# A change to a kernel

A Trainium2 kernel in raw Bass. Each change is traced through the code before it is run; then its result is given, and at the end why.

## The inputs

From the reference program:

~~~python
kernel_name = 'mk_hybrid_d1_jaxref_r8_95f911'
~~~

The reference program's inputs, by name, type and shape:

~~~text
L0_attn_a_x: float32 [2, 1024, 128]
L0_attn_a_W_kv_down: float32 [128, 128]
L0_attn_a_W_k_up: float32 [128, 128]
L0_attn_a_W_v_up: float32 [128, 128]
L0_attn_a_W_q: float32 [128, 128]
L0_attn_a_W_q_rope: float32 [128, 32]
L0_attn_a_W_k_rope: float32 [128, 32]
L0_attn_a_W_o: float32 [128, 128]
L0_attn_b_qkv_weights: float32 [128, 384]
L0_ffn_router_w: float32 [8, 128]
L0_ffn_w1: float32 [8, 128, 512]
L0_ffn_b1: float32 [8, 512]
L0_ffn_w2: float32 [8, 512, 128]
L0_ffn_b2: float32 [8, 128]
~~~

## The kernel

This version passes the check below. Parts that the changes do not touch are left out, as marked.

~~~python
from contextlib import ExitStack
import concourse.bass as bass
import numpy as np
from concourse import mybir
ALU = mybir.AluOpType
ACT = mybir.ActivationFunctionType
AX = mybir.AxisListType
F32 = mybir.dt.float32
BF16 = mybir.dt.bfloat16
I32 = mybir.dt.int32
F32R = mybir.dt.float32r
P = 128
B, T, D = 2, 1024, 128
NT = B * T // P
NH, HD, DR = 16, 8, 32
CH = 512
NCH = B * T // CH
# ... lines 18 to 20 left out
CAPACITY = max(1, int(T * 2.0 / NE) + 1)
EPS = 1e-5
GUESS = float(0x5F3759DF)
GH = 4
NG = NH // GH
GROUPS = B * NG
VW = 32
QSLOT, KSLOT = (0, 0, 1), (0, 1, 0)
NBUF = 3
WAYS, STRIP = 4, 64
KB, MB = len(QSLOT) * HD, STRIP - 1
R2 = len(QSLOT) * DR
M0 = R2 + len(QSLOT) * HD
NEG = -1.0e30
QT = T // P
# ... lines 36 to 71 left out
TURN = [(j, len(PIECES[c])) for j, (n, c) in enumerate(HALVES)]
# ... lines 73 to 159 left out
def rope_new(n):
    return n < NBUF or n // NG != (n - NBUF) // NG
def rope_load(n):
    return rope_new(n) and n % NG == 0
# ... lines 164 to 173 left out
    for semaphore in semaphores:
        engine.nop().then_inc(semaphore, 1)
def constants(nc, ctx, m, a):
    sem = lambda name: ctx.enter_context(nc.semaphore(name))
    made, loaded = sem("c_made"), sem("c_loaded")
    turned = sem("c_turned")
    with ExitStack() as local:
# ... lines 181 to 186 left out
        with nc.Block() as block:
# ... lines 188 to 209 left out
            def _(act):
# ... lines 211 to 214 left out
                for i, src in enumerate((a["W_q_rope"], a["W_k_rope"])):
                    act.dma_start(m.w_rope[:, i, 0, :], src).then_inc(m.weights_in, 16)
                    act.dma_start(m.w_rope[:, i, 1, :].rearrange("p (s r) -> p s r", s=2)[:, 0, :],
                                  src[:, DR // 2:DR]).then_inc(m.weights_in, 16)
                    act.dma_start(m.w_rope[:, i, 1, :].rearrange("p (s r) -> p s r", s=2)[:, 1, :],
                                  src[:, 0:DR // 2]).then_inc(m.weights_in, 16)
# ... lines 221 to 261 left out
def chunk_norm_vector(dve, m, s, c):
    for t in chunk_tiles(c):
        dve.tensor_scalar(m.xn[:, t, :], m.x[:, t, :], m.mv[:, t, 0:1], m.sc[:, 2, t:t + 1],
                          ALU.subtract, ALU.mult).then_inc(s.xn_by_vector, 1)
def chunk_join(dve, m, s, c):
    rows = slice(c * TPC, (c + 1) * TPC)
    s.link(dve, dve.tensor_tensor(m.x[:, rows, :], m.x[:, rows, :], m.attn[:, rows, :], ALU.add))
class NormSemaphores:
    def __init__(self, sem, by_vector):
        self.chain, self.scaled = sem("norm"), sem("scaled")
        self.xn_by_act, self.xn_by_vector = sem("xn_by_act"), sem("xn_by_vector")
        self.by_vector = by_vector
        self.by_act = [c for c in range(NCH) if c not in by_vector]
        self.count = 0
    def mark(self, instruction):
        instruction.then_inc(self.chain, 1)
        self.count += 1
        return self.count
    def link(self, dve, instruction):
        dve.wait_ge(self.chain, self.mark(instruction))
    def wait_xn(self, pe, t):
        c, i = divmod(t, TPC)
        if c in self.by_vector:
            pe.wait_ge(self.xn_by_vector, self.by_vector.index(c) * TPC + i + 1)
        else:
            pe.wait_ge(self.xn_by_act, self.by_act.index(c) * TPC + i + 1)
class Memory:
    pass
IDLE = {"project": {"a": 0, "b": 36}, "attend": {"a": 34, "b": 10}, "piece": 2, "sum": 8, "turn": [(24, 0, 8, 0), (4, 4, 22, 0)],
        "logits": [(4, 4, 3, 3), (4, 4, 3, 3)]}
def keep_busy(pe, m, to, count):
    for _ in range(count):
        pe.matmul(to.rearrange("p (a w) -> p a w", a=2), m.ident_b[:, :], m.mask_s[:, :, :], start=True, stop=True,
                  skip_group_check=True)
def load_group(eng, m, kind, n, loaded, sides="kq"):
    if kind == "b":
        for side, t in ((side, {"k": m.k2, "q": m.q2}[side][n % WAYS]) for side in sides):
            for h in range(GH):
                at = h % 2 * STRIP
                eng.dma_start(t[at:at + KB, h // 2, :].bitcast(F32),
                              m.scratch[side][n, :, :, h * T:(h + 1) * T].rearrange("s d t -> (s d) t")
                              ).then_inc(loaded[n % WAYS], 16)
        return
    for side, t in ((side, {"k": m.k2, "q": m.q2}[side][n % NBUF]) for side in sides):
        if n and rope_load(n):
            eng.dma_start(t[0:R2, 0, :].bitcast(F32),
                          m.scratch["r"][n // NG, "qk".index(side), :, :, :].rearrange("s d t -> (s d) t")
                          ).then_inc(loaded[n % NBUF], 16)
        eng.dma_start(t[R2:M0, :, :].bitcast(F32), m.scratch[side][n, :, :, :].rearrange("s d (h t) -> (s d) h t", h=GH)
                      ).then_inc(loaded[n % NBUF], 16)
class Stage:
    pass
def project_stage(nc, ctx, m, a, kind, sb, loaded):
    k = f"p{kind}"
    sem = lambda name: ctx.enter_context(nc.semaphore(f"{k}_{name}"))
    s = NormSemaphores(sem, [0])
    turned, xt_ready = sem("turned"), sem("xt_ready")
    mm, copied, split = sem("mm"), sem("copied"), sem("split")
    chain, first, ones_set = sem("chain"), sem("first"), sem("ones_set")
    stored_q, stored_k = ([sem(f"stored_{side}{b}") for b in range(B)] for side in "qk")
    latent = kind == "a"
    if latent:
        rope_in, tab_in = [sem(f"rope_in_{side}") for side in "qk"], sem("tab_in")
        fuse_mm, fused = sem("fuse_mm"), sem("fused")
    per = 3 if latent else 2
    xn_ps, one_ps, q_ps, k_ps, v_ps = m.banks[:, 0:2, :], m.banks[:, 2, :], m.banks[:, 3, :], m.banks[:, 4, :], m.banks[:, 5, :]
    q_hl, k_hl = m.q_hl, m.k_hl
    wq = sb("wq", [P, D], F32)
    if latent:
        wk, wv, wr, w_kv_t = (sb(f"w{n}", [P, D], F32) for n in ("k", "v", "r", "kv_t"))
        r_ps = [m.banks[:, 6 + i, :] for i in range(2)]
        rot_all, tab_all = sb("rot", [P, 2, CH], F32), sb("tab", [P, 2, T], F32R)
        turns, rot, tab = rot_all[:, 0, :], rot_all[0:2 * DR, 1, :], tab_all[:, 0, :].bitcast(F32)
        r_hl = m.q2[2][0:2 * DR, :, :].rearrange("p (i b) t -> p i (b t)", i=2)
    n_mm = 4 if latent else 3
    parts = len(KSLOT)
    stores_q = [len(QSLOT) * (NG - 1), len(QSLOT) * (NG + 1)]
    stored_r = sem("stored_r") if latent else None
    stores_k = [parts * (NG - 1), parts * (NG + 1)]
    as_rows = lambda w: w.rearrange("p (g d h) -> p g d h", g=NG, h=GH)
    by_row = lambda w: w.rearrange("p (g h d) -> p g d h", g=NG, h=GH)
    def k_dst(c, part):
        if latent:
            return k_hl[:, part, c * CH:(c + 1) * CH]
        b, s0, n = c * CH // T, (c * CH % T) // HD, CH // HD
        return k_hl[:, part, b * T:(b + 1) * T].rearrange("p (b s) -> p b s", b=HD)[:, :, s0:s0 + n]
    def k_src():
        return k_ps if latent else k_ps.rearrange("p (s b) -> p b s", b=HD)
    def vector(dve):
        link = chainer(dve, chain)
        link(dve.tensor_copy(as_rows(wq[:, :]), by_row(m.w_q[:, :] if latent else m.w_qkv[:, 0:D])))
        chunk_measure(dve, m, s, 0)
        chunk_measure(dve, m, s, 1)
        chunk_scale(dve, m, s, 0, 2)
        dve.wait_ge(s.scaled, 2)
        chunk_norm_vector(dve, m, s, 0)
        chunk_measure(dve, m, s, 2)
        chunk_measure(dve, m, s, 3)
        chunk_scale(dve, m, s, 2, 2)
        for c in range(NCH):
            tok = slice(c * CH, (c + 1) * CH)
            dve.wait_ge(first, 2 * c + 1)
            dve.tensor_tensor(q_hl[:, 1, tok], q_ps, q_hl[:, 0, tok].bitcast(F32), ALU.subtract
                              ).then_inc(split, 1)
            dve.wait_ge(first, 2 * c + 2)
            dve.tensor_tensor(k_dst(c, 1), k_src(), k_dst(c, 0).bitcast(F32), ALU.subtract).then_inc(split, 1)
            if latent:
                dve.wait_ge(mm, n_mm * c + 3)
                if c == 0:
                    dve.wait_ge(tab_in, 16)
                pos = slice(c * CH % T, c * CH % T + CH)
                link(dve.tensor_tensor(turns, r_ps[c % 2], tab[:, pos], ALU.mult))
                link(dve.tensor_tensor(rot, turns[0:2 * DR, :], turns[2 * DR:, :], ALU.add))
# ... lines 375 to 384 stand in the diff
            act.wait_ge(fuse_mm, 1)
            act.activation(w_kv_t[:, :], one_ps[:, 0:P], ACT.Copy).then_inc(fused, 1)
            for sw in range(2):
                act.activation(wr[:, 2 * sw * DR:(2 * sw + 1) * DR], m.w_rope[:, 0, sw, :], ACT.Copy).then_inc(fused, 1)
            act.wait_ge(fuse_mm, 2)
            act.activation(as_rows(wk[:, :]), by_row(one_ps[:, P:2 * P]), ACT.Copy).then_inc(fused, 1)
            act.activation(wv[:, :], one_ps[:, 2 * P:3 * P], ACT.Copy).then_inc(fused, 1)
            for sw in range(2):
                act.activation(wr[:, (2 * sw + 1) * DR:(2 * sw + 2) * DR], one_ps[:, 3 * P + sw * DR:3 * P + (sw + 1) * DR],
                               ACT.Copy).then_inc(fused, 1)
        def take(c):
            act.wait_ge(turned, c + 1)
            act.activation(m.xt[:, c * CH:(c + 1) * CH], xn_ps[:, c % 2, :], ACT.Copy).then_inc(xt_ready, 1)
        take(0)
        chunk_norm(act, m, s, 1, 2)
        for c in range(NCH):
            tok = slice(c * CH, (c + 1) * CH)
            base = n_mm * c
            act.wait_ge(mm, base + 1)
            act.activation(q_hl[:, 0, tok], q_ps, ACT.Copy).then_inc(first, 1)
            if c + 2 < NCH:
                chunk_norm(act, m, s, c + 2, 4)
            act.wait_ge(mm, base + 2)
# ... lines 408 to 416 stand in the diff
    def tensor(pe):
        def turn(c):
            for i in range(TPC):
                s.wait_xn(pe, c * TPC + i)
                if c >= 2 and i == 0:
                    pe.wait_ge(xt_ready, c - 1)
                last = pe.transpose(xn_ps[:, c % 2, i * P:(i + 1) * P], m.xn[:, c * TPC + i, :], m.ident[:, :])
            last.then_inc(turned, 1)
        if latent:
            pe.transpose(one_ps[:, 0:P], m.w_kv[:, :], m.ident[:, :]).then_inc(fuse_mm, 1)
            pe.wait_ge(fused, 1)
            for at, w in ((1, m.w_k), (2, m.w_v)):
                pe.matmul(one_ps[:, at * P:(at + 1) * P], w_kv_t[:, :], w[:, :], start=True, stop=True)
            pe.matmul(one_ps[:, 3 * P:3 * P + 2 * DR], w_kv_t[:, :], m.w_rope[:, 1, :, :].rearrange("p s r -> p (s r)"),
                      start=True, stop=True).then_inc(fuse_mm, 1)
        keep_busy(pe, m, one_ps[:, 0:2 * P], IDLE["project"][kind])
        turn(0)
        for c in range(NCH):
            tok = slice(c * CH, (c + 1) * CH)
            pe.wait_ge(xt_ready, c + 1)
            xt = m.xt[:, tok]
            if c:
                pe.wait_ge(split, per * (c - 1) + 1)
            if c == 0:
                pe.wait_ge(chain, 1)
                if latent:
                    pe.wait_ge(fused, 7)
            pe.matmul(q_ps, wq[:, :], xt,
                      start=True, stop=True).then_inc(mm, 1)
            if c + 1 < NCH:
                turn(c + 1)
            if c:
                pe.wait_ge(split, per * (c - 1) + 2)
            pe.matmul(k_ps, wk[:, :] if latent else m.w_qkv[:, D:2 * D], xt, start=True, stop=True).then_inc(mm, 1)
            if latent:
                if c >= 2:
                    pe.wait_ge(split, per * (c - 1))
                pe.matmul(r_ps[c % 2], wr[:, :], xt, start=True, stop=True).then_inc(mm, 1)
            if c:
                pe.wait_ge(copied, c)
            for i in range(TPC):
                last = pe.matmul(v_ps[:, i * P:(i + 1) * P], m.xt[:, c * CH + i * P:c * CH + (i + 1) * P],
                                 wv[:, :] if latent else m.w_qkv[:, 2 * D:3 * D], start=True, stop=True)
            last.then_inc(mm, 1)
    def gpsimd(pool):
        if latent:
            link = chainer(pool, ones_set)
            for par in range(2):
# ... lines 465 to 470 stand in the diff
            for q, k in zip(m.q2, m.k2):
                link(pool.memset(q[:, :, :].bitcast(F32), 0.0))
                link(pool.memset(k[:, :, :].bitcast(F32), 1.0))
    def store_q(sp, b, groups, done):
        for g in groups:
            for s, part in enumerate(QSLOT):
                sp.dma_start(m.scratch["q"][b * NG + g, s, :, :].rearrange("d (h t) -> (d h) t", h=GH),
                             q_hl[g * GH * HD:(g + 1) * GH * HD, part, b * T:(b + 1) * T].bitcast(F32)
                             ).then_inc(done, 16)
    def store_k(sp, b, groups, done):
        for g in groups:
            rows = k_hl[g * GH * HD:(g + 1) * GH * HD, :, b * T:(b + 1) * T].bitcast(F32)
            for s, part in enumerate(KSLOT):
                to = m.scratch["k"][b * NG + g, s, :, :]
                if latent:
                    sp.dma_start(to.rearrange("d (h t) -> (d h) t", h=GH), rows[:, part, :]).then_inc(done, 16)
                else:
                    sp.dma_start(to.rearrange("b (p s) -> p b s", p=GH * HD),
                                 rows[:, part, :].rearrange("p (b s) -> p b s", b=HD)).then_inc(done, 16)
    def store_r(sp, b, done):
        if latent:
            for s in range(len(QSLOT)):
                for i, part in enumerate((QSLOT[s], KSLOT[s])):
                    sp.dma_start(m.scratch["r"][b, i, s, :, :],
                                 r_hl[DR * i:DR * (i + 1), part, b * T:(b + 1) * T].bitcast(F32)).then_inc(done, 16)
    def sync(sp):
        if latent:
            for i, t in enumerate(m.k2):
                sp.dma_start(t[M0:M0 + 1, :, :].rearrange("o h (q t) -> o (h q) t", t=P).bitcast(F32), m.ones[0:GH * QT, :]
                             ).then_inc(loaded[i], 16)
        sp.wait_ge(split, per + 1)
# ... lines 502 to 511 stand in the diff
        sp.wait_ge(stored_k[1], 16 * len(KSLOT))
        load_group(sp, m, kind, 0, loaded, "k")
        store_q(sp, 0, range(1, NG), stored_q[0])
        if latent:
            sp.wait_ge(split, per * NCH)
            store_r(sp, 1, stored_r)
            store_q(sp, 1, range(NG // 2), stored_q[1])
    def first_keys(act):
        store_k(act, 0, range(1, NG), stored_k[0])
        if latent:
            store_q(act, 1, range(NG // 2, NG), stored_q[1])
    def second_group(sp):
        sp.wait_ge(stored_q[0], 16 * stores_q[0])
        sp.wait_ge(stored_k[0], 16 * stores_k[0])
        if not latent:
            sp.wait_ge(ones_set, 2 * WAYS)
        load_group(sp, m, kind, 1, loaded)
    def second_batch(sp):
        if not latent:
            sp.wait_ge(split, per * NCH)
            store_q(sp, 1, range(NG), stored_q[1])
        store_k(sp, 1, range(NG), stored_k[1])
    stage = Stage()
    stage.vector, stage.scalar, stage.tensor, stage.gpsimd, stage.sync = vector, scalar, tensor, gpsimd, sync
    stage.stored_q, stage.stores_q, stage.stored_k, stage.stores_k = stored_q, stores_q, stored_k, stores_k
    if latent:
        stage.free, stage.rope_in, stage.stored_r = (rot_all, tab_all), rope_in, stored_r
    stage.copied, stage.split, stage.splits = copied, split, per * NCH
    stage.first_keys, stage.second_group, stage.second_batch = first_keys, second_group, second_batch
    return stage
def attention_stage(nc, ctx, m, a, kind, sb, loaded, before, norm):
    k = f"t{kind}"
    latent = kind == "a"
    sem = lambda name: ctx.enter_context(nc.semaphore(f"{k}_{name}"))
    scale = float(1.0 / np.sqrt(HD + DR)) if latent else float(1.0 / np.sqrt(HD))
    NH2 = len(HALVES)
    RING = RINGS[kind]
    m_in = [sem(f"m_in{i}") for i in range(2)]
    v_ready = sem("v_ready")
    st_ready, exp_done, pv_done = sem("st_ready"), sem("exp_done"), sem("pv_done")
    ring_ready, ring_done = sem("ring_ready"), sem("ring_done")
    masked = sem("masked")
    if latent:
        rope_set, near_rope, far_rope = sem("rope_set"), sem("near_rope"), sem("far_rope")
    diagonal = lambda c, s: 4 * c <= SETS[c][s][0]
    masks_before = lambda i, s: GH * (3 * i + s - 4 * HALVES[i][1])
    m_joined, o_copied, o_chain = sem("m_joined"), sem("o_copied"), sem("o_chain")
    q2, k2, vg = m.q2, m.k2, m.vg
    if latent:
        pt = [t[:, i, :].rearrange("p (h w) -> p h w", h=GH).bitcast(F32) for t in (m.q_hl, m.k_hl) for i in range(2)]
    else:
        pt = [sb(f"pt_{i}", [P, GH, CH], F32) for i in range(NPT)]
    mearly = [sb(f"mearly_{i}", [P, GH, TPC], F32) for i in range(2)]
    mlate = [sb(f"mlate_{i}", [P, GH, 2 * TPC], F32) for i in range(2)]
    mjoin = [sb(f"mjoin_{i}", [P, GH, TPC], F32) for i in range(2)]
    mt = [sb(f"mt_{i}", [GH * TPC, P], F32R) for i in range(2)]
    ot = sb("ot", [P, CH], F32)
    rsum = [sb(f"rsum_{i}", [P, TPC, GH], F32) for i in range(2)]
    st = [m.banks[:, i, :] for i in range(NST)]
    mx = [m.banks[:, NST + 2 * i:NST + 2 * i + 2, :] for i in range(2)]
    o_ps = m.banks[:, 7, :]
    if latent:
        raw, parts = before.free
        raw_in, parts_out, parted, part_chain = [[sem(f"{n}{i}") for i in range(2)] for n in ("raw_in", "parts_out")] + [sem("parted"), sem("part_chain")]
    m_in_count = lambda j: 16 * GH * (j // 2 + 1)
    late = {j: sum(1 for n, c in HALVES[:j + 1] if c == 1) for j in range(NH2)}
    def head_rows(t, n, h, columns, with_max):
        if latent:
            return t[n % NBUF][0:M0 + with_max, h, columns]
        at = h % 2 * STRIP
        return t[n % WAYS][at:at + MB + with_max, h // 2, columns]
    def m_rows(eng, j, heads=range(GH)):
        n, c = HALVES[j]
        eng.wait_ge(ring_done, RING[TURN[j]] + 1)
        for h in heads:
            columns = slice(c * CH, (c + 1) * CH)
            at = h % 2 * STRIP + MB
            row = q2[n % NBUF][M0:M0 + 1, h, columns] if latent else q2[n % WAYS][at:at + 1, h // 2, columns]
            eng.dma_start(row.rearrange("o (q t) -> o q t", t=P).bitcast(F32),
# ... lines 591 to 594 left out
                     parts[:, w % 2, :].rearrange("p (i n) -> p i n", i=2).bitcast(F32)).then_inc(parts_out[w % 2], 16)
    def matrix_in(sp, w):
        e = w // 2
        to = raw[:, w % 2, :]
        if w % 2 == 0:
            sp.dma_start(to, a["w1"][e, :, :]).then_inc(raw_in[w % 2], 16)
        else:
            sp.dma_start(to.rearrange("p (j d) -> p j d", j=HB), a["w2"][e, :, :].rearrange("(j p) d -> p j d", p=P)
                         ).then_inc(raw_in[w % 2], 16)
    def sync(sp):
        m_rows(sp, 0, range(0, GH, 2))
        before.second_group(sp)
        if latent:
            before.second_batch(sp)
        for i, (n, c) in enumerate(HALVES):
            if i + 1 < NH2:
                m_rows(sp, i + 1)
            if i == 0 and latent:
                sp.wait_ge(before.stored_k[1], 16 * before.stores_k[1])
                load_group(sp, m, kind, 2, loaded)
                sp.wait_ge(before.stored_q[1], 16 * before.stores_q[1])
            if i == 0 and not latent:
                before.second_batch(sp)
                load_group(sp, m, kind, 2, loaded)
                load_group(sp, m, kind, 3, loaded)
                sp.wait_ge(before.stored_q[1], 16 * before.stores_q[1])
                sp.wait_ge(before.stored_k[1], 16 * before.stores_k[1])
            if i == LAST[n] and n + (NBUF if latent else WAYS) < GROUPS:
                sp.wait_ge(st_ready, UNIT0[i + 1])
                if latent and rope_load(n + NBUF):
                    sp.wait_ge(before.stored_r, 16 * 2 * len(QSLOT))
                load_group(sp, m, kind, n + (NBUF if latent else WAYS), loaded)
            if latent and i == 0:
                for w in range(2):
                    matrix_in(sp, w)
            if latent and c == 1:
                for w in range(2):
                    matrix_out(sp, 2 * n + w)
                for w in range(2 if n + 1 < NE else 0):
                    matrix_in(sp, 2 * (n + 1) + w)
        if latent:
            for i in range(2):
                sp.wait_ge(parts_out[i], 16 * NE)
    def gpsimd(pool):
        def spread_rope(n, side, h):
            all_t = q2 if side == "q" else k2
            source = all_t[(n if rope_load(n) else n // NG * NG) % NBUF]
            pool.tensor_copy(all_t[n % NBUF][0:R2, h, :], source[0:R2, 0, :]).then_inc(rope_set, 1)
        def copy_v(n):
            b, g = n // NG, n % NG
            pool.wait_ge(before.copied, NCH // B * (b + 1))
            if n >= 2:
                pool.wait_ge(pv_done, SET0[LAST[n - 2] + 1])
            pool.tensor_copy(vg[n % 2][:, :, :, 0:HD],
                             m.v[:, b * QT:(b + 1) * QT, g * GH * HD:(g + 1) * GH * HD]
                             .rearrange("p t (h d) -> p t h d", h=GH)).then_inc(v_ready, 1)
        def mask(i, s, h):
            n, c = HALVES[i]
            pool.wait_ge(exp_done, UNIT0[i] + s * GH + h + 1)
            block = pt[(SET0[i] + s) % NPT][:, h, :]
            if len(SETS[c][s]) == 2:
                both = block.rearrange("p (a w) -> p a w", a=4)[:, 0:4:3, :]
                pool.affine_select(out=both, in_=both, compare_op=ALU.is_ge, fill=0.0, base=0,
                                   pattern=[[0, 2], [1, P]], channel_multiplier=-1).then_inc(masked, 1)
            else:
                pool.affine_select(out=block[:, 0:P], in_=block[:, 0:P], compare_op=ALU.is_ge, fill=0.0, base=0,
                                   pattern=[[1, P]], channel_multiplier=-1).then_inc(masked, 1)
        def part(w):
            high, low = (parts[:, w % 2, i * HID:(i + 1) * HID] for i in range(2))
            pool.wait_ge(raw_in[w % 2], 16 * (w // 2 + 1))
            if w >= 2:
                pool.wait_ge(parts_out[w % 2], 16 * (w // 2))
            pool.tensor_copy(high, raw[:, w % 2, :]).then_inc(part_chain, 1)
# ... lines 668 to 679 stand in the diff
                for h in range(GH):
                    spread_rope(n, "k", h)
                    spread_rope(n, "q", h)
                if n == 1:
                    copy_v(1)
        else:
            copy_v(1)
        for i, (n, c) in enumerate(HALVES):
            new = {LAST[g] + 1: g + NBUF for g in range(GROUPS - NBUF)}.get(i, 0) if latent else 0
            heads = range(GH - rope_copies(new), GH)
            if new and heads:
                if rope_load(new):
                    pool.wait_ge(loaded[new % NBUF], 16 * loads_of(kind, new))
                else:
                    pool.wait_ge(st_ready, UNIT0[LAST[new - NBUF] + 1])
                for h in heads:
                    spread_rope(new, "k", h)
            if latent and c == 1:
                for w in range(2):
                    part(2 * n + w)
            for s in range(4 * c, 4 * c + 3):
                for h in range(GH):
                    mask(i, s, h)
                for h in heads:
                    if min(GH - 1 - h, 2) == s - 4 * c:
                        spread_rope(new, "q", h)
            if i == LAST[n] and n + 2 < GROUPS:
                copy_v(n + 2)
    def tensor(pe):
        def slot(key):
            at = RING[key]
            if at >= 2:
                pe.wait_ge(ring_done, at - 1)
            return mx[at % 2]
        def max_piece(j, x):
            n, c = HALVES[j]
            if x == 0 and j == FIRST[n]:
                pe.wait_ge(loaded[n % (NBUF if latent else WAYS)], 16 * loads_of(kind, n))
                if latent and n == 0:
                    pe.wait_ge(near_rope, 2)
                elif latent and rope_new(n):
                    pe.wait_ge(rope_set, 2 * sum(rope_copies(g) for g in range(n + 1)))
            if latent and (j, x) == (0, 2):
                pe.wait_ge(far_rope, 2 * (GH - 2))
            to = slot((j, x))
            for products, masks in PIECES[c][x][0]:
                for h, q, k0, w, bank, col in products:
                    last = pe.matmul(to[:, bank, col:col + w], head_rows(q2, n, h, slice(q * P, (q + 1) * P), 0),
                                     head_rows(k2, n, h, slice(k0, k0 + w), 0), start=True,
                                     stop=k0 + w != (q + 1) * P, skip_group_check=True)
                for bank, col, apart in masks:
                    if apart == 256:
                        out = to[:, bank, :].rearrange("p (a w) -> p a w", a=2)[:, :, col:col + P]
                    elif apart == P:
                        out = to[:, bank, col:CH].rearrange("p (a w) -> p a w", w=P)
                    else:
                        out = to[:, bank, col:col + P].rearrange("p (a w) -> p a w", w=P)
                    last = pe.matmul(out, m.ident_b[:, :], m.mask_s[:, 0:2 if apart else 1, :],
                                     start=False, stop=True, skip_group_check=True)
            last.then_inc(ring_ready, 1)
        def turn_m(j):
            n, c = HALVES[j]
            if c == 0:
                pe.wait_ge(ring_done, RING[j, len(PIECES[0]) - 1] + 1)
            else:
                pe.wait_ge(m_joined, late[j])
            to = slot(TURN[j])
            src = mearly[j % 2] if c == 0 else mjoin[j % 2]
            pe.transpose(to[0:GH * TPC, 0, 0:P], src[:, :, :].rearrange("p h q -> p (h q)"),
                         m.ident[:, :]).then_inc(ring_ready, 1)
        def turn_o(i):
            pe.wait_ge(o_copied, i + 1)
            to = slot(("o", i))
            for t in range(TPC):
                last = pe.transpose(to[:, 0, t * P:(t + 1) * P], ot[:, t * P:(t + 1) * P], m.ident[:, :])
            last.then_inc(ring_ready, 1)
        def score_unit(i, v):
            n, c = HALVES[i]
            s, h = divmod(v, GH)
            u = UNIT0[i] + v
            if v == 0:
                pe.wait_ge(m_in[i % 2], m_in_count(i))
            if u >= NST:
                pe.wait_ge(exp_done, u - NST + 1)
            for key, q0, w, col in set_tiles(c, s)[0]:
                last = pe.matmul(st[u % NST][:, col:col + w], head_rows(k2, n, h, slice(key * P, (key + 1) * P), 1),
                                 head_rows(q2, n, h, slice(c * CH + q0, c * CH + q0 + w), 1),
                                 start=True, stop=True, skip_group_check=True)
            last.then_inc(st_ready, 1)
        def values(i, s):
            n, c = HALVES[i]
            pe.wait_ge(exp_done, UNIT0[i] + (s + 1) * GH)
            if diagonal(c, s):
                pe.wait_ge(masked, masks_before(i, s) + GH)
            if s == 0:
                pe.wait_ge(v_ready, n + 1)
                if i:
                    pe.wait_ge(o_copied, i)
            for key, q0, w, col in set_tiles(c, s)[0]:
                for h in range(GH):
                    last = pe.matmul(o_ps[VW * h:VW * (h + 1), q0:CH], vg[n % 2][:, key, h, :],
                                     pt[(SET0[i] + s) % NPT][:, h, col:col + w], start=(key == 0),
                                     stop=(s == len(SETS[c]) - 1), skip_group_check=True)
            last.then_inc(pv_done, 1)
        def pieces(u):
            for j, x in BESIDE[u]:
                if (j, x) == TURN[j]:
                    turn_m(j)
                else:
                    max_piece(j, x)
                if u < 0:
                    keep_busy(pe, m, st[0][:, 0:2 * P], IDLE["piece"])
        pe.wait_ge(before.split, before.splits)
        pe.wait_ge(before.copied, NCH)
        keep_busy(pe, m, st[0][:, 0:2 * P], IDLE["attend"][kind])
        pieces(-1)
        for i, (n, c) in enumerate(HALVES):
            for v in range(NU[i]):
                score_unit(i, v)
                for w in (v,) if latent else (v - 1, v)[:v % 2 * 2]:
                    pieces(UNIT0[i] + w)
                    if w == TURN_O[kind] and i:
                        turn_o(i - 1)
                if v % GH == GH - 1:
                    for s in BURST[kind][c][v // GH]:
                        if s < 0 and i:
                            values(i - 1, s + len(SETS[HALVES[i - 1][1]]))
                        elif s >= 0:
                            values(i, s)
        for s in (-2, -1):
            values(NH2 - 1, s + len(SETS[HALVES[NH2 - 1][1]]))
        turn_o(NH2 - 1)
    def scalar(act):
        def copy_o(i):
            act.wait_ge(pv_done, SET0[i + 1])
            if i:
# ... lines 816 to 822 stand in the diff
        if latent:
            act.wait_ge(before.split, before.splits)
        before.first_keys(act)
        m_rows(act, 0, range(1, GH, 2))
        for b in range(B if latent else 0):
            act.wait_ge(before.stored_q[b], 16 * before.stores_q[b])
        for i, (n, c) in enumerate(HALVES):
            for v in range(NU[i]):
                s, h = divmod(v, GH)
                u, at, cols = UNIT0[i] + v, SET0[i] + s, set_tiles(c, s)[1]
                act.wait_ge(st_ready, u + 1)
                if h == 0 and at >= NPT:
                    act.wait_ge(pv_done, at - NPT + 1)
                if latent and h == 0 and at == NPT // 2:
                    for b in range(B):
                        act.wait_ge(before.stored_k[b], 16 * before.stores_k[b])
                act.activation(pt[at % NPT][:, h, 0:cols], st[u % NST][:, 0:cols], ACT.Exp,
                               scale=scale).then_inc(exp_done, 1)
                if v == COPY_O[kind] and i:
                    copy_o(i - 1)
        copy_o(NH2 - 1)
    def vector(dve):
        def take_max(j, x):
            n, c = HALVES[j]
            at = RING[j, x]
            dve.wait_ge(ring_ready, at + 1)
            rows = (mearly if c == 0 else mlate)[j % 2]
            for how, col, w, h, q in PIECES[c][x][1]:
                src = mx[at % 2][:, :, col:col + w]
                if how == "two":
                    dst = rows[:, h:h + 2, q]
                else:
                    src = mx[at % 2][:, :, :].rearrange("p b (a w) -> p b a w", a=2)
                    dst = rows[:, :, q].rearrange("p (a b) -> p b a", a=2)
                last = dve.tensor_reduce(dst, src, AX.X, ALU.max, negate=True)
            last.then_inc(ring_done, 1)
        def join(j):
            dve.wait_ge(ring_done, RING[j, len(PIECES[1]) - 1] + 1)
            dve.tensor_tensor(mjoin[j % 2][:, :, :], mlate[j % 2][:, :, 0:TPC], mlate[j % 2][:, :, TPC:],
                              ALU.min).then_inc(m_joined, 1)
        def copy_m(j):
            at = RING[TURN[j]]
            dve.wait_ge(ring_ready, at + 1)
            if j >= 2:
                dve.wait_ge(m_in[j % 2], m_in_count(j - 2))
            dve.tensor_copy(mt[j % 2][:, :], mx[at % 2][0:GH * TPC, 0, 0:P]).then_inc(ring_done, 1)
        def normalise(i):
            n, c = HALVES[i]
            b, g = n // NG, n % NG
            at = RING["o", i]
            dve.wait_ge(ring_ready, at + 1)
            turned = mx[at % 2][:, 0, :].rearrange("p (i h w) -> p i h w", i=TPC, h=GH)
            dve.reciprocal(rsum[i % 2][:, :, :], turned[:, :, :, HD]).then_inc(o_chain, 1)
            dve.wait_ge(o_chain, i + 1)
            dst = m.attn[:, b * QT + c * TPC:b * QT + (c + 1) * TPC, g * GH * HD:(g + 1) * GH * HD]
            each = rsum[i % 2][:, :, :].rearrange("p i (h o) -> p i h o", o=1).to_broadcast([P, TPC, GH, HD])
            dve.tensor_tensor(dst.rearrange("p t (h d) -> p t h d", h=GH), turned[:, :, :, 0:HD], each,
                              ALU.mult).then_inc(ring_done, 1)
        def pieces(u):
            for j, x in BESIDE[u]:
                if (j, x) == TURN[j]:
                    copy_m(j)
                else:
                    take_max(j, x)
# ... lines 887 to 893 stand in the diff
            if i == NH2 - 1 and not latent:
                dve.wait_ge(ring_done, RING["o", LAST[NG - 1]] + 1)
                for c in range(NCH // B):
                    chunk_join(dve, m, norm, c)
                    chunk_measure(dve, m, norm, c)
                chunk_scale(dve, m, norm, 0, NCH // B)
                dve.wait_ge(norm.scaled, NCH // B)
                for c in range(NCH // B):
                    chunk_norm_vector(dve, m, norm, c)
            for v in range(NU[i]):
                pieces(UNIT0[i] + v)
                if v == TURN_O[kind] and i:
                    normalise(i - 1)
        if not latent:
            dve.wait_ge(ring_done, RING["o", NH2 - 2] + 1)
            chunk_join(dve, m, norm, 3)
            chunk_measure(dve, m, norm, 3)
        normalise(NH2 - 1)
    stage = Stage()
    stage.vector, stage.scalar, stage.tensor, stage.gpsimd, stage.sync = vector, scalar, tensor, gpsimd, sync
    return stage
def project_and_attend(nc, ctx, m, a, kind, norm):
    loaded = [ctx.enter_context(nc.semaphore(f"loaded_{kind}{i}")) for i in range(NBUF if kind == "a" else WAYS)]
    with ExitStack() as local:
        sb = lambda name, shape, dt: local.enter_context(nc.sbuf_tensor(f"{kind}_{name}", shape, dt))
        shape, count = ([P, GH, T], NBUF) if kind == "a" else ([P, GH // 2, T], WAYS)
        m.q2, m.k2 = [[sb(f"{side}2_{i}", shape, F32R) for i in range(count)] for side in "qk"]
        m.q_hl, m.k_hl = sb("q_hl", [P, 2, B * T], F32R), sb("k_hl", [P, 2, B * T], F32R)
        m.banks = local.enter_context(nc.psum_tensor(f"{kind}_banks", [P, 8, CH], F32))
        project = project_stage(nc, ctx, m, a, kind, sb, loaded)
        attend = attention_stage(nc, ctx, m, a, kind, sb, loaded, project, norm)
        with nc.Block() as block:
            @block.sync
            def _(sp):
                project.sync(sp)
                attend.sync(sp)
            @block.gpsimd
            def _(pool):
                project.gpsimd(pool)
                attend.gpsimd(pool)
            @block.tensor
            def _(pe):
                project.tensor(pe)
                attend.tensor(pe)
            @block.scalar
            def _(act):
                project.scalar(act)
                attend.scalar(act)
            @block.vector
            def _(dve):
                project.vector(dve)
                attend.vector(dve)
def feed_forward_stage(nc, ctx, m, a, k, sb, banks, out, norm):
    sem = lambda name: ctx.enter_context(nc.semaphore(f"f{k}_{name}"))
    projected, last_layer = k == 0, k == 1
    attn_turned, attn_copied, attn_mm = sem("attn_turned"), sem("attn_copied"), sem("attn_mm")
    chain = sem("chain")
    order = (0, 1, 2, 3) if projected else (0, 1, 3, 2)
    place = {c: i for i, c in enumerate(order)}
    turned, x_taken, x_split = sem("turned"), sem("x_taken"), sem("x_split")
    logits_ready, exp_done, scored = sem("logits_ready"), sem("exp_done"), sem("scored")
    rows_turned, count_ready, total_ready = sem("rows_turned"), sem("count_ready"), sem("total_ready")
    h_mm, gelu_done, h_high, h_low = sem("h_mm"), sem("gelu_done"), sem("h_high"), sem("h_low")
    y_mm, kept, gated = sem("y_mm"), sem("kept"), sem("gated")
    gates_out, sum_ready, sum_turned, finished = sem("gates_out"), sem("sum_ready"), sem("sum_turned"), sem("finished")
    peak, e_x, total, score = sb("peak", [P, NT]), sb("e", [P, NT, NE]), sb("total", [P, NT]), sb("score", [P, NT, NE])
    rows = sb("rows", [P, P])
    trial, drop = sb("trial", [P, 1], I32), sb("drop", [P, 1], I32)
    above, count, totals = sb("above", [P, P]), sb("count", [P, 2], BF16), sb("totals", [P, 2])
    tied, rank, need, take = sb("tied", [P, P]), sb("rank", [P, P]), sb("need", [P, 1]), sb("take", [P, P])
    gate_rows = sb("gate_rows", [P, P])
    xr = [sb(f"xr_{i}", [P, B * T], F32R) for i in range(2)]
    w1r, w2r = [[sb(f"w{w}r_{i}", [P, 2, HID], F32R) for i in range(2)] for w in (1, 2)]
# ... lines 967 to 984 left out
    def sync(sp):
        def matrix(e, w, to):
# ... lines 987 to 991 left out
            sp.dma_start(to[e % 2][:, :, :].bitcast(F32), m.scratch["w"][e, w, :, :, :]).then_inc(m.w_in[w][e % 2], 16)
# ... lines 993 to 1171 left out
    def vector(dve):
# ... lines 1173 to 1176 left out
        def split(c):
# ... lines 1178 to 1184 left out
        def gate(q):
# ... lines 1186 to 1192 left out
            to = total_t[:, chunk(c)]
            part = to if first <= q < first + NCH else scaled[n % 2][:, :]
            dve.scalar_tensor_tensor(out=part, in0=source, scalar=m.b2_t[:, q // NCH:q // NCH + 1], in1=spread[n % NGS],
# ... lines 1196 to 1199 left out
            add = dve.tensor_tensor(to, to, part, ALU.add)
# ... lines 1201 to 1208 left out
        if projected:
# ... lines 1210 to 1217 left out
            for c in order:
                split(c)
        else:
# ... lines 1221 to 1225 left out
            for c in order:
                split(c)
# ... lines 1228 to 1303 left out
def block_kernel(nc, a, out):
    with ExitStack() as ctx:
# ... lines 1306 to 1309 left out
        m.xt = sb("xt", [P, B * T])
# ... lines 1311 to 1323 left out
        m.w_rope = sb("w_rope", [P, 2, 2, DR])
# ... lines 1325 to 1328 left out
        m.vg = [sb(f"vg_{i}", [P, T // P, GH, VW]) for i in range(2)]
        m.weights_in = ctx.enter_context(nc.semaphore("weights_in"))
        m.scratch = {n: nc.dram_tensor(f"scratch_{n}", (GROUPS, len(QSLOT), HD, GH * T), F32).ap()
                     for n in "qk"}
        m.scratch["r"] = nc.dram_tensor("scratch_r", (B, 2, len(QSLOT), DR, T), F32).ap()
        m.scratch["gate"] = nc.dram_tensor("scratch_gate", (NT, NE, P), F32).ap()
        m.scratch["w"] = nc.dram_tensor("scratch_w", (NE, 2, P, 2, HID), F32).ap()
# ... lines 1336 to 1347 left out
def tables():
    inv = (1.0 / np.float32(10000.0) ** (np.arange(0, DR, 2, dtype=np.float32) / np.float32(DR))).astype(np.float32)
    angle = np.outer(np.arange(T, dtype=np.float32), inv).astype(np.float32).T
# ... lines 1351 to 1362 left out
def kernel(**inputs):
# ... lines 1364 to 1372 left out
    out = nc.dram_tensor("out_0", (B, T, D), F32, kind="ExternalOutput").ap()
# ... lines 1374 to 1376 left out
~~~

## The check

Each version is built for the chip and then run in the instruction-level simulator with its race detector on. The run must end, and the outputs must be finite and agree with the reference within bounds. A version can fail by a data race, a semaphore race, a deadlock, NaN or inf, wrong values, a read of memory that it has not written, or a refusal by the build. The simulator fills memory that was never written with NaN and refuses most reads of bytes that still belong to an earlier tile.

## Change 1, to the kernel above

~~~diff
--- before.py
+++ after.py
@@ -375,10 +375,9 @@
                 link(dve.tensor_copy(r_hl[:, 0, tok], rot))
                 dve.tensor_tensor(r_hl[:, 1, tok], rot, r_hl[:, 0, tok].bitcast(F32), ALU.subtract
                                   ).then_inc(split, 1)
-    def rope_rows(eng, i, to, slots):
+    def rope_rows(pool, i, to, slots):
         for s, part in enumerate(slots):
-            eng.dma_start(to[DR * s:DR * (s + 1), 0, :].bitcast(F32),
-                          r_hl[DR * i:DR * (i + 1), part, 0:T].bitcast(F32)).then_inc(rope_in[i], 16)
+            pool.tensor_copy(to[DR * s:DR * (s + 1), 0, :], r_hl[DR * i:DR * (i + 1), part, 0:T]).then_inc(rope_in[i], 1)
     def scalar(act):
         if latent:
             act.dma_start(tab, a["rope"].rearrange("k p t -> (k p) t")).then_inc(tab_in, 16)
@@ -408,9 +407,6 @@
             act.activation(k_dst(c, 0), k_src(), ACT.Copy).then_inc(first, 1)
             if c + 1 < NCH:
                 take(c + 1)
-            if latent and c == 2:
-                act.wait_ge(split, 2 * per)
-                rope_rows(act, 1, m.k2[0], KSLOT)
             act.wait_ge(mm, n_mm * (c + 1))
             act.activation(m.v[:, c * TPC:(c + 1) * TPC, :],
                            v_ps.rearrange("p (t n) -> p t n", t=TPC), ACT.Copy).then_inc(copied, 1)
@@ -465,6 +461,9 @@
                 link(pool.memset(m.vg[par][:, :, :, :], 0.0))
             for par in range(2):
                 link(pool.memset(m.vg[par][:, :, :, HD:HD + 1], 1.0))
+            pool.wait_ge(split, 2 * per)
+            rope_rows(pool, 1, m.k2[0], KSLOT)
+            rope_rows(pool, 0, m.q2[0], QSLOT)
         else:
             link = chainer(pool, ones_set)
             pool.wait_ge(s.scaled, NCH)
@@ -502,10 +501,7 @@
         store_q(sp, 0, [0], stored_q[1])
         sp.wait_ge(split, per + 2)
         store_k(sp, 0, [0], stored_k[1])
-        if latent:
-            sp.wait_ge(split, 2 * per)
-            rope_rows(sp, 0, m.q2[0], QSLOT)
-        else:
+        if not latent:
             sp.wait_ge(ones_set, 2)
         sp.wait_ge(stored_q[1], 16 * len(QSLOT))
         load_group(sp, m, kind, 0, loaded, "q")
@@ -668,12 +664,13 @@
             pool.wait_ge(part_chain, w + 1)
             pool.tensor_tensor(low, raw[:, w % 2, :], high.bitcast(F32), ALU.subtract).then_inc(parted, 1)
         if latent:
-            pool.wait_ge(before.rope_in[1], 16 * len(KSLOT))
+            pool.wait_ge(before.rope_in[1], len(KSLOT))
+            pool.wait_ge(before.rope_in[0], len(QSLOT))
             for h in range(2, GH):
                 pool.tensor_copy(k2[0][0:R2, h, :], k2[0][0:R2, 0, :]).then_inc(far_rope, 1)
         copy_v(0)
         if latent:
-            pool.wait_ge(before.rope_in[0], 16 * len(QSLOT))
+            pool.wait_ge(before.rope_in[0], len(QSLOT))
             for n in range(1, NBUF):
                 if n == 2:
                     pool.wait_ge(before.stored_r, 16 * 2 * len(QSLOT))
@@ -816,7 +813,7 @@
                 act.wait_ge(ring_ready, RING["o", i - 1] + 1)
             act.activation(ot[:, :], o_ps, ACT.Copy).then_inc(o_copied, 1)
         if latent:
-            act.wait_ge(before.rope_in[0], 16 * len(QSLOT))
+            act.wait_ge(before.rope_in[0], len(QSLOT))
             for h in range(1, GH):
                 act.activation(q2[0][0:R2, h, :], q2[0][0:R2, 0, :].bitcast(F32), ACT.Copy
                                ).then_inc(near_rope if h == 1 else far_rope, 1)
@@ -887,7 +884,7 @@
                     if HALVES[j][1] == 1 and x == len(PIECES[1]) - 1:
                         join(j)
         if latent:
-            dve.wait_ge(before.rope_in[1], 16 * len(KSLOT))
+            dve.wait_ge(before.rope_in[1], len(KSLOT))
             dve.tensor_copy(k2[0][0:R2, 1, :], k2[0][0:R2, 0, :]).then_inc(near_rope, 1)
         pieces(-1)
         for i in range(NH2):
~~~

### Trace

1. Hunks in order.
 - `rope_rows`: DMA becomes `pool.tensor_copy`, increment 16 becomes 1; it touches `m.k2[0]`, `m.q2[0]`, `r_hl` (a view of `m.q2[2]`) and `rope_in[i]`.
 - `scalar`: at `c == 2`, a wait on `split` and the k-side `rope_rows` go.
 - `gpsimd` latent branch: a wait `split >= 2 * per` and both `rope_rows` calls are added after the `vg` memsets.
 - `sync`: the latent wait `split >= 2 * per` and the q-side `rope_rows` go.
 - attention `gpsimd`: the thresholds on `rope_in` become slot counts, and a wait on `rope_in[0]` is added before the far copies.
 - attention `scalar` and `vector`: `rope_in` thresholds lose the factor 16.

2. Shapes. `QSLOT` and `KSLOT` have three entries, so `R2 = 96` and `M0 = 96 + 24 = 120`. `r_hl = m.q2[2][0:2 * DR, :, :].rearrange("p (i b) t -> p i (b t)", i=2)` is [64, 2, 2048]. The source `r_hl[DR * i:DR * (i + 1), part, 0:T]` is [32, 1024]. The destination `to[DR * s:DR * (s + 1), 0, :]` is [32, 1024] at partitions 0, 32, 64. Shapes match, and the three slots fill exactly 0:96.

3. Legality on GpSimd. Both operands are SBUF, never PSUM. Each has dim 0 stepping one row and a contiguous last dim, and both are F32R. For i=1, s=0 the source starts at 32 and the destination at 0; for i=0, s=2 it is 0 to 64. All starts are multiples of 32, all lengths 32. Would such a quadrant shift be refused? The GPSIMD reference in the Trainium skill says core k works on its own 16 partitions, but gives no rule that input and output must start together, so it does not settle the shift. In the passing code DVE shifts partitions 64 to 0 with `turns[2 * DR:, :]`, but that is a different engine. This remains the residual risk.

4. Are source bytes written before the copy? With `per = 3`, `split` goes up for q, k, r of each chunk. After chunk 1's r subtraction it is 6 = `2 * per`. All increments are DVE's, in its order. Chunk 0 writes columns 0:512, chunk 1 writes 512:1024, together 0:T. The high part is written under `link(dve.tensor_copy(r_hl[:, 0, tok], rot))`, waited by DVE before the low part that increments `split`. So `pool.wait_ge(split, 2 * per)` covers both parts.

5. Does DVE overwrite them while Pool reads? Chunk 2 writes columns 1024:1536 and chunk 3 writes 1536:2048. In `q2[2]`, part 0 columns 0:T are head 0 and part 1 columns 0:T are head 2; the later chunks land in heads 1 and 3. The bytes are disjoint.

6. Other writers of the destinations. `load_group` for n=0 writes `t[R2:M0]`, partitions 96:120, and for n=0 has no rope DMA (`if n and ...`). The ones row is partition 120. `m_rows` also writes row 120. Nothing else shown touches partitions 0:96, head 0, of `q2[0]` or `k2[0]` early. The 0.0 and 1.0 memsets over `q2`, `k2` are in the `else` branch, not run for latent. Disjoint.

7. Counts. `rope_in[1]` receives three increments, `rope_in[0]` three, all from Pool. Waits: Pool 3 and 3, ACT 3 on `rope_in[0]`, DVE 3 on `rope_in[1]`, and the later Pool wait 3. Every wait asks for the final total, so no partial count can satisfy it. No printed wait keeps the factor 16.

8. Pool against itself. Consecutive Pool instructions do not order the Q7 cores, per the GPSIMD reference. The six new copies read `q2[2]` and write `k2[0]` or `q2[0]`, so none reads another's output. The first dependent read is `pool.tensor_copy(k2[0][0:R2, h, :], k2[0][0:R2, 0, :])`, behind `pool.wait_ge(before.rope_in[1], len(KSLOT))`. `spread_rope(1, "q", h)` reads `q2[0]` behind the `rope_in[0]` wait.

9. Is `r_hl` overwritten too early? `spread_rope(2, "q", h)` writes `q2[2][0:96]`. Before it Pool has waited for both `rope_in` totals, so its own reads are complete, and `pool.wait_ge(before.stored_r, 16 * 2 * len(QSLOT))` waits for 96, six DMAs: 3 slots times 2 sides from `store_r(sp, 1, stored_r)`. The group-2 DMA writes only partitions 96:120, outside `r_hl`.

10. PE readers. For n=0, `max_piece` waits `near_rope` 2: one from ACT after `rope_in[0]`, one from DVE after `rope_in[1]`. Head 0, written by Pool, is thereby ordered on both sides, and head 1 directly. Heads 2 and 3 wait `far_rope` 2 * 2 = 4: Pool gives two, ACT gives two. The total is unchanged.

11. Removed waits. On SP, `split >= 6` went. What followed was `store_q(sp, 0, range(1, NG), ...)`, reading `q_hl` columns 0:T. The line `sp.wait_ge(split, per + 1)` gives 4, which covers q of chunk 1; `per + 2` gives 5 for k. The first halves in part 0 come from ACT and DVE waited `first` before subtracting, so they are ordered through `split`. `raw` aliases `rot_all`, and SP writes it in `matrix_in` only after `sp.wait_ge(split, per * NCH)`, still present. Covered.

12. On ACT, the same wait went at `c == 2`. The next ACT work reads `v_ps` after `mm`, and `q_ps` after `mm`; neither needs r. `first_keys` is behind `act.wait_ge(before.split, before.splits)`. No dependence is lost.

13. Deadlock. Pool now blocks in the project stage on `split` 6. DVE reaches it through `first` (ACT), `mm` (PE) and `tab_in` (ACT's DMA). PE waits `xt_ready`, `split`, `chain`, `fused`, `copied` and the norm semaphores, none raised by Pool in the latent branch. Pool's `vg` memsets come earlier. The new attention wait on `rope_in[0]` is met by copies already issued on Pool. There is no cycle.

14. Values. `spread_rope` already copies F32R to F32R on Pool, and the r parts are already F32R outputs of DVE, so a second rounding to that format changes nothing. The slot-to-part mapping is the same loop as with the DMA.

15. Weighing. No ordering, count or shape fault was found. The riskiest new access is Pool's read of `r_hl` inside `q2[2]`, closed by `pool.wait_ge(split, 2 * per)` before it and by the `rope_in` and `stored_r` waits before its reuse. What stays open is whether the partition-shifting Pool copy is accepted by the build. The forecast is a pass.

Verdict before the run: it passes the check (chance of passing: 90 in 100).

### Result

The version failed with a semaphore race.

~~~text
SemaphoreRace: Activation (I-3214) increments semaphore 131:pa_stored_q1 from 112 to 128 and is not ordered after SP (I-153)'s wait for it >= 48, which can be met by SP (I-145) (incremented it to 16), SP (I-146) (incremented it to 32), SP (I-147) (incremented it to 48) and also by SP (I-146) (incremented it to 32), SP (I-147) (incremented it to 48) and this update: on hardware the wait may pass after either.
~~~

## Trying a fix

The message concerns `stored_q[1]`. In `sync`, SP issues `store_q(sp, 0, [0], stored_q[1])`, three DMAs reaching 48, and waits for `16 * len(QSLOT)`, which is 48. Activation adds to the same semaphore through `store_q(act, 1, range(NG // 2, NG), stored_q[1])` in `first_keys`; its update from 112 to 128 is ordered after neither that wait nor all three increments. Before the change, ACT waited on `rope_in[0]`, raised by DMAs that SP issued behind the three stores, and that completion carried the order. Change 1's Pool `tensor_copy` in `rope_rows` depends only on `split`, so the link is gone. ACT must be ordered after the first 48; waiting for 48 directly before its stores does that and keeps the copies on Pool. `stored_k[1]` is raised by SP alone.

~~~diff
--- before.py
+++ after.py
@@ -516,4 +516,5 @@
         store_k(act, 0, range(1, NG), stored_k[0])
         if latent:
+            act.wait_ge(stored_q[1], 16 * len(QSLOT))
             store_q(act, 1, range(NG // 2, NG), stored_q[1])
     def second_group(sp):
~~~

SP's batch-1 stores follow its own wait, and ACT's stores now follow the new one, so only the first three stores can meet either wait for 48. No total changes. Deadlock is unlikely, because those three stores need only `split` at `per + 1`, which ACT's project work has already helped to reach. The remaining risk is another order that the removed rope DMAs carried; the printed waits on `stored_q[0]`, `stored_k` and `stored_r` ask for totals or stay on SP. Chance of passing: 88 in 100.

The patched version passed the check.

The run confirms that ordering ACT behind the first three q stores removes the race, and that the Pool copies build and give accepted values; the patched version was not run on a chip. It cures the fault: the Pool copies stay, and ACT's six stores and what follows them on ACT give up overlap with those three. A separate semaphore for them would avoid that. The dropped waits on `split` were not tested alone.

## Why change 1 failed

A wait for at least a count is safe from an uncounted increment ordered after the wait or after the increments it counted. Before the change the second held, likely by the strongly ordered semaphore writes that the DMA page of the Trainium skill describes: q stores and rope DMAs all have 32 rows, so each uses 16 engines. ACT's other gate, `act.wait_ge(before.split, before.splits)`, descends from no SP store.

On a chip, passing early would let `load_group` read `scratch` before I-145 lands. The DMA page warns of in-flight DMAs sharing a semaphore. However, ACT starts only after `split` 12, and strong ordering spans queues, so actual harm is unclear (not run).

The trace in hindsight. Step 12's "No dependence is lost." is too wide: it holds for the data that ACT reads after the wait removed at `c == 2`, but not for the change, and the step asked about nothing else. Step 11 looked at the wait removed on SP, and not at what the rope DMAs removed with it had carried. Step 7 saw that the `rope_in[0]` increments now come "all from Pool", but checked only totals. No step asked what ACT's wait on `rope_in[0]` had ordered while SP's DMAs raised it, or listed the incrementers of `stored_q[1]`.

The printed code shows that `first_keys` raises `stored_q[1]` from ACT, while `sync` waits for the partial value 48 of a total of 16 * 15 = 240.

Step 15's "No ordering, count or shape fault was found" therefore falls. The shift doubted in step 3 was no fault for the check, since the patched version keeps those Pool copies. Cores counted from each operand's start partition also correct its fixed "own 16 partitions" reading.

To carry over. When a semaphore's producer moves to another engine, list what its waiters were ordered after through the old producer. Then recheck each of those orders: for the bytes that the waiters, or whatever follows them, touch later, and for every partial-count wait on a semaphore that they later increment.
